# A change to a kernel

A Trainium2 kernel in raw Bass. Each change is traced through the code before it is run; then its result is given, and at the end why.

## The inputs

From the reference program:

~~~python
kernel_name = 'mk_cond_seq_d1_seqx_r2_45b632'
~~~

The reference program's inputs, by name, type and shape:

~~~text
x: float32 [2, 2048, 512]
cond_1024: float32 [2, 512]
L0_cond_Wqkv: float32 [512, 1536]
L0_cond_Wproj: float32 [512, 512]
L0_cond_bproj: float32 [512]
L0_cond_W1: float32 [512, 2048]
L0_cond_b1: float32 [2048]
L0_cond_W2: float32 [2048, 512]
L0_cond_b2: float32 [512]
L0_cond_g1: float32 [512]
L0_cond_be1: float32 [512]
L0_cond_g2: float32 [512]
L0_cond_be2: float32 [512]
L0_cond_Wada: float32 [512, 3072]
L0_cond_bada: float32 [3072]
~~~

## The kernel

This version passes the check below. Parts that the changes do not touch are left out, as marked.

~~~python
from contextlib import ExitStack
import concourse.bass as bass
from concourse import mybir
F32 = mybir.dt.float32
F32R = mybir.dt.float32r
BF16 = mybir.dt.bfloat16
ACT = mybir.ActivationFunctionType
ALU = mybir.AluOpType
AX = mybir.AxisListType
P = 128
BATCH, SEQ, D = 2, 2048, 512
HEADS, HD = 16, 32
# ... lines 13 to 16 left out
CH = 512
NCH = TOK // CH
TT = CH // P
GH = P // HD
NG = BATCH * HEADS // GH
KEYT = SEQ // P
QC = SEQ // CH
# ... lines 24 to 34 left out
def await_count(eng, carrier, sem, value):
    eng.wait_ge(sem, value)
    eng.sem_inc(carrier, 1)
class Common:
    def __init__(self, nc, ctx):
        def sb(name, shape, dt=F32):
            return ctx.enter_context(nc.sbuf_tensor(name, shape, dt))
        def dram(name, shape):
            return nc.dram_tensor(name, shape, F32, kind="Internal").ap()
# ... lines 44 to 57 left out
def wave(eng, body, chunks, peel=2):
# ... lines 59 to 69 left out
def phase_qkv(nc, K, x, cond, wada, bada, vecs, wqkv):
    with ExitStack() as ctx:
        def sb(name, shape, dt=F32):
            return ctx.enter_context(nc.sbuf_tensor(name, shape, dt))
# ... lines 74 to 129 left out
        held = sem("a_wait_carrier")
        block = ctx.enter_context(nc.Block())
        def part(w):
            return slice(w * D, (w + 1) * D)
        @block.sync
        def _(sp):
            sp.dma_start(cnd[:, 0, :], cond).then_inc(v_loaded, 16)
            for at, v in vecs:
                n = v.shape[0] // P
                sp.dma_start(vrow[at:at + n, :], v.rearrange("(t p) -> t p", p=P)).then_inc(v_loaded, 16)
# ... lines 140 to 144 left out
            for w in range(3):
                if w == 1:
                    sp.wait_ge(w_loaded[0], 16)
                sp.dma_start(w_raw[:, :, part(w)], wqkv[:, part(w)].rearrange("(t p) n -> p t n", p=P)).then_inc(w_loaded[w], 16)
            load_x(1, 1)
            with nc.sync.Fori(1, NCH // 2) as i:
                for u in range(2):
                    n = 2 * i + u
                    await_count(sp, held, x_free, n - 1)
                    load_x(n, u)
        @block.gpsimd
        def _(pool):
# ... lines 157 to 165 left out
            nc.gpsimd.tensor_tensor(w_lo[:, :, part(1)], w_raw[:, :, part(1)], raw(w_hi[:, :, part(1)]), ALU.subtract).then_inc(w_split[1], 1)
        @block.scalar
        def _(act):
# ... lines 169 to 172 left out
            for w in range(3):
                act.wait_ge(w_loaded[w], 16)
                nc.scalar.activation(w_hi[:, :, part(w)], w_raw[:, :, part(w)], ACT.Copy).then_inc(w_hi_ready, 1)
# ... lines 176 to 178 left out
            def body(n, u, more):
                if more:
                    std(n + 1)
                for j in range(2 * KT):
                    act.wait_ge(acc_ready, NT * n + j + 1 + 1)
                    nc.scalar.activation(st_hi[:, j // KT, j % KT, :], acc[j % 4][:, :], ACT.Copy).then_inc(hi_ready, 1)
                    if j == KT:
                        store_qk(n, 0)
                store_qk(n, 1)
                act.wait_ge(v_ready, n + 1)
                act.dma_start(K.v[bass.ds(n * CH, CH), :].rearrange("(t p) d -> p t d", p=P),
                              st_v[:, :, :]).then_inc(v_stored, 16)
                for half in range(2):
                    act.wait_ge(qk_stored[half], 32 * (n + 1))
                act.wait_ge(v_stored, 16 * (n + 1))
# ... lines 194 to 200 left out
        def _(dve):
# ... lines 202 to 206 left out
            dve.sem_inc(tp_free, 2)
            dve.sem_inc(acc_free, 4)
# ... lines 209 to 211 left out
            nc.vector.tensor_tensor(cnd[:, 2, :], cnd[:, 1, :], cnd[:, 0, :], ALU.mult).then_inc(silu_r, 1)
# ... lines 213 to 217 left out
            def norm(n, u):
                at = [0]
                def lk(ins):
                    at[0] += 1
                    ins.then_inc(chain, 1)
                    dve.wait_ge(chain, n * CHAINS + at[0])
# ... lines 224 to 227 left out
                dve.sem_inc(held, 1)
# ... lines 229 to 231 left out
                nc.vector.tensor_scalar(ve[:, :], mv[:, :, 1], EPS, None, ALU.add).then_inc(var_ready, 1)
# ... lines 233 to 235 left out
                for t in range(TT):
                    nc.vector.tensor_scalar(xn[:, t, :], xs[:, u, t, :], mv[:, t, 0:1], rstd[:, t:t + 1],
                                            ALU.subtract, ALU.mult).then_inc(xn_ready, 1)
                dve.wait_ge(xn_ready, TT * (n + 1))
                dve.sem_inc(x_free, 1)
            def modulate(n, u, t):
                b = n // (NCH // BATCH)
                dve.wait_ge(tp_ready, n * KT + t + 1 + 1)
                nc.vector.tensor_scalar(y32[:, t % 2, :], tp[t % 2][:, :], aff(b, 0, t), aff(b, 1, t),
                                        ALU.mult, ALU.add).then_inc(tp_free, 1)
# ... lines 246 to 254 left out
            def body(n, u, more):
                if more:
                    norm(n + 1, 1 - u)
                    dve.wait_ge(acc_ready, NT * n + 1)
                for j in range(NT):
                    if more and 0 <= j - AHEAD < KT:
                        modulate(n + 1, 1 - u, j - AHEAD)
                    if j < 2 * KT:
                        dve.wait_ge(hi_ready, 2 * KT * n + j + 1)
                        nc.vector.tensor_tensor(st_lo[:, j // KT, j % KT, :], acc[j % 4][:, :],
                                                raw(st_hi[:, j // KT, j % KT, :]), ALU.subtract).then_inc(acc_free, 1)
                    else:
                        dve.wait_ge(acc_ready, NT * n + j + 1 + 1)
                        ins = nc.vector.tensor_copy(st_v[:, j - 2 * KT, :], acc[j % 4][:, :])
                        ins.then_inc(acc_free, 1)
                dve.wait_ge(acc_free, NT * (n + 1) + 4)
                dve.sem_inc(v_ready, 1)
            def w_low(w):
                dve.wait_ge(w_hi_ready, w + 1)
                nc.vector.tensor_tensor(w_lo[:, :, part(w)], w_raw[:, :, part(w)], raw(w_hi[:, :, part(w)]), ALU.subtract).then_inc(w_split[w], 1)
# ... lines 275 to 290 left out
        def _(pe):
# ... lines 292 to 307 left out
            pe.sem_inc(tp_ready, 1)
            pe.sem_inc(acc_ready, 1)
            def turn(n, t):
                pe.wait_ge(tp_free, n * KT + t + 1)
                if t == 0:
                    pe.wait_ge(xn_ready, TT * (n + 1))
                for s in range(TT):
                    ins = nc.tensor.transpose(tp[t % 2][:, s * P:(s + 1) * P], xn[:, s, t * P:(t + 1) * P], K.ident[:, :])
                ins.then_inc(tp_ready, 1)
            def body(n, u, more):
                pe.wait_ge(xm_ready, 2 * KT * (n + 1))
                for j in range(NT):
                    if more and 0 <= j - AHEAD < KT:
                        turn(n + 1, j - AHEAD)
                    pe.wait_ge(acc_free, NT * n + j + 1)
                    if j % KT == 0:
                        pe.wait_ge(w_split[j // KT], 1)
                    for t in range(KT):
                        if j < 2 * KT:
                            cols = slice(j * P, (j + 1) * P)
                            ops = terms(w_hi[:, t, cols], w_lo[:, t, cols], xm_hi[:, u, t, :], xm_lo[:, u, t, :])
                        else:
                            cols = slice((j - 2 * KT) * P, (j - 2 * KT + 1) * P)
                            ops = terms(xm_hi[:, u, t, cols], xm_lo[:, u, t, cols], w_hi[:, t, 2 * D:], w_lo[:, t, 2 * D:])
                        for k, (a, b) in enumerate(ops):
                            ins = nc.tensor.matmul(acc[j % 4][:, :], a, b, start=(t == 0 and k == 0),
                                                   stop=(t == KT - 1 and k == 2))
                    ins.then_inc(acc_ready, 1)
            for t in range(KT):
# ... lines 337 to 343 stand in the diff
        self.NS = len(self.steps)
        self.NB = self.NS // 2
        self.last = [self.steps.index((pos, (c + 1) * TT - 1)) for pos, c in enumerate(self.order)]
        self.last_block = [s // 2 for s in self.last]
        LATER = 3
        self.batch = [[(pos, h, t, kc, min(CH, (c * TT + t + 1) * P - kc * CH))
# ... lines 350 to 363 stand in the diff
            if kt not in pooled:
                self.released.append(done)
            elif kt == pooled[0]:
                self.released.append(done + 1)
            else:
                done += 1
                self.adds.append(s)
                self.released.append(done)
# ... lines 372 to 391 stand in the diff
    def first_direct(self, s):
        pos, _ = self.steps[s]
        return self.direct(s) and not any(self.direct(r) for r in range(s) if self.steps[r][0] == pos)
    def diagonal(self, s):
        pos, kt = self.steps[s]
        return kt >= self.order[pos] * TT
    def mid(self, s):
        pos, kt = self.steps[s]
        return max(0, kt - self.order[pos] * TT) * P
# ... lines 401 to 416 stand in the diff
    L = Plan()
    ROWS, MROWS = 3 * HD, 3 * HD + 2
    BUF = 5
    RING = 3
# ... lines 421 to 427 stand in the diff
    with ExitStack() as ctx:
        def sb(name, shape, dt=F32):
            return ctx.enter_context(nc.sbuf_tensor(name, shape, dt))
# ... lines 431 to 434 left out
        k_st = sb("k_st", [P, 2, GH, SEQ], F32R)
        q_st = sb("q_st", [P, 2, GH, CH], F32R)
        qx_st = sb("qx_st", [P, 2, GH, CH], F32R)
        v_sb = sb("v_sb", [P, 2, KEYT, P])
        prob = sb("prob", [P, BUF, GH, CH])
        psum_k = sb("psum_k", [P, 2, GH, CH])
        o_raw = sb("o_raw", [P, 2, CH])
# ... lines 442 to 448 stand in the diff
        part = sb("part", [P, 2, MROW, QC])
        mcol = sb("mcol", [P, 2, MROW])
        m_hi = sb("m_hi", [MROW, 2, P], F32R)
        m_lo = sb("m_lo", [MROW, 2, P], F32R)
        st = [pb(f"st{i}", [P, CH]) for i in range(RING)]
        mx = [pb(f"mx{i}", [P, CH]) for i in range(RING)]
        o_ps = pb("o_ps", [P, CH])
        r_ps = pb("r_ps", [P, CH])
        ring = mx + st
        ones_ready = sem("b_ones_ready")
        k_loaded = [[sem(f"b_k_loaded{u}{kc}") for kc in range(QC)] for u in range(2)]
# ... lines 460 to 464 left out
        mx_ready = sem("b_mx_ready")
        mx_free = sem("b_mx_free")
# ... lines 467 to 471 left out
        pool_added = sem("b_pool_added")
        r_ready = sem("b_r_ready")
        r_taken = sem("b_r_taken")
        r_inverted = sem("b_r_inverted")
        r_spread = sem("b_r_spread")
        o_copied = sem("b_o_copied")
        o_done = sem("b_o_done")
        o_stored = [sem(f"b_o_stored{u}") for u in range(2)]
        o_sb_free = sem("b_o_sb_free")
# ... lines 481 to 483 left out
        held = sem("b_wait_carrier")
        held_dve = sem("b_dve_wait_carrier")
# ... lines 486 to 489 left out
        def exp_count(g, tiles):
            return GH * L.NS * g + tiles + 1
        def pv_count(g, steps):
            return L.NS * g + steps + BUF
        def add_count(g, n):
            return L.NA * g + n + L.NA
        def mask_count(g, n):
            return L.ND * g + n
        def item_count(g, n):
# ... lines 499 to 512 stand in the diff
                return g // (HEADS // GH), g % (HEADS // GH)
            def load_k(g, u, kc):
                b, gg = place(g)
                cols = slice(kc * CH, (kc + 1) * CH)
                for row, hl in enumerate((0, 1, 0)):
# ... lines 518 to 520 left out
            def load_queries(g, pos, dst, loaded):
# ... lines 522 to 532 left out
            def store_m_load_q(g, pos):
                load_queries(g, pos, q_st, q_loaded)
                await_count(sp, held, m_ready, 2 * (QC * g + pos + 1))
                for hl, t in enumerate((m_hi, m_lo)):
                    sp.dma_start(K.m[pos, hl, :].rearrange("(r n) -> r n", n=P), raw(t[:, pos % 2, :])).then_inc(m_stored, 16)
                await_count(sp, held, m_stored, 32 * (QC * g + pos + 1) + 64)
# ... lines 539 to 545 stand in the diff
                await_count(sp, held, o_done, QC * g + pos + 1 + 2)
                c = L.order[pos]
                sp.dma_start(K.o[bass.ds(g, 1), :, c * CH:(c + 1) * CH].rearrange("g r n -> (g r) n"),
                             o_sb[:, pos % 2, :]).then_inc(o_stored[pos % 2], 16)
            def stored_o(g, pos):
                await_count(sp, held, o_stored[pos % 2], 16 * (2 * g + pos // 2 + 1))
                sp.sem_inc(o_sb_free, 1)
            sp.sem_inc(m_stored, 64)
            load_qx(0, 0)
            for kc in range(QC)[::-1]:
                load_k(0, 0, kc)
            load_qx(0, 1)
            load_v(0, 0)
# ... lines 559 to 565 stand in the diff
                        load_k(g + 1, 1 - u, kc)
                    await_count(sp, held, pv_done, pv_count(g, 0))
                    load_v(g + 1, 1 - u)
                jobs_done(g, 1)
                load_qx(g, 3)
                store_m_load_q(g, 1)
                jobs_done(g, 2)
                if more:
# ... lines 574 to 597 stand in the diff
            nc.gpsimd.memset(raw(k_st[ROWS:MROWS, :, :, :]), 1.0).then_inc(ones_ready, 1)
            pool.sem_inc(pool_added, L.NA)
            def select(g, s):
                n, m = L.selects.index(s), L.mid(s)
                await_count(pool, held_pool, exp_done, exp_count(g, GH * (s + 1)))
                tri = prob[:, s % BUF, :, m:m + P]
                nc.gpsimd.affine_select(out=tri, in_=tri, compare_op=ALU.is_ge, fill=0.0, base=0,
                                        pattern=[[0, GH], [1, P]], channel_multiplier=-1).then_inc(masked, 1)
            def add(g, s):
                n = L.adds.index(s)
                pos, kt = L.steps[s]
                dst = psum_k[:, pos % 2, :, :]
                pool.wait_ge(exp_done, exp_count(g, GH * (s + 1)))
                if L.diagonal(s):
                    pool.wait_ge(masked, mask_count(g, L.selects.index(s) + 1))
                if kt == L.POOLED[L.order[pos]][1]:
                    pool.wait_ge(r_ready, r_count(g, 1 if pos == 2 else -1))
                    src = prob[:, (s - 1) % BUF, :, :]
                else:
# ... lines 617 to 623 stand in the diff
                    if s - 1 in L.adds:
                        add(g, s - 1)
            per_group(nc.gpsimd, body)
        @block.scalar
        def _(act):
            act.sem_inc(exp_done, 1)
            act.sem_inc(o_done, 2)
            act.sem_inc(o_copied, 1)
            def exps(g, s):
                m = L.mid(s)
                act.wait_ge(pv_done, pv_count(g, s + 1 - BUF))
                n = L.released[s - BUF] if s >= BUF else L.released[s - BUF] - L.NA
                act.wait_ge(pool_added, add_count(g, n))
                for h in range(GH):
                    n = GH * s + h
                    act.wait_ge(st_ready, st_count(g, n + 1))
                    nc.scalar.activation(prob[:, s % BUF, h, m:], st[n % RING][:, m:], ACT.Exp, scale=SCALE).then_inc(exp_done, 1)
            def load_ada(n):
                act.dma_start(ada[:, n % 2, :, :], wada[:, (M0 + n * KT) * P:(M0 + (n + 1) * KT) * P]
                              .rearrange("(t p) n -> p t n", p=P)).then_inc(ada_loaded[n % 2], 16)
            def copy(g, pos):
# ... lines 645 to 651 stand in the diff
                            exps(g, s)
                        elif more:
                            exps(g + 1, s - L.NS)
                        if not more and s in LOAD_AT:
                            n = LOAD_AT.index(s) + 2
                            act.wait_ge(mod_ready, n - 1)
                            load_ada(n)
                    if b - 1 in L.last_block:
                        copy(g, L.last_block.index(b - 1))
# ... lines 661 to 663 left out
            exps(0, 1)
            per_group(nc.scalar, body)
        @block.vector
# ... lines 667 to 691 stand in the diff
                dve.wait_ge(m_ready, 2 * n + 1)
                nc.vector.scalar_tensor_tensor(out=m_lo[:, pos % 2, :], in0=m, scalar=-1.0, in1=raw(m_hi[:, pos % 2, :]),
# ... lines 694 to 732 stand in the diff
            links = [0]
            def link(ins):
                links[0] += 1
                ins.then_inc(chain, 1)
                dve.wait_ge(chain, links[0])
            for b in range(BATCH):
                link(nc.vector.tensor_tensor(K.mod[:, b, M0:M1], mod_ps[:, b, :], K.vcol[:, V_BADA + M0:V_BADA + M1], ALU.add))
                link(nc.vector.tensor_scalar(one_sc[:, b, :], K.mod[:, b, M_SCM:M_SCM + KT], 1.0, None, ALU.add))
                link(nc.vector.tensor_tensor(K.aff2[:, b, 0, :], one_sc[:, b, :], K.vcol[:, V_G2:V_G2 + KT], ALU.mult))
                link(nc.vector.tensor_tensor(K.aff2[:, b, 1, :], one_sc[:, b, :], K.vcol[:, V_BE2:V_BE2 + KT], ALU.mult))
                link(nc.vector.tensor_tensor(K.aff2[:, b, 1, :], K.aff2[:, b, 1, :], K.mod[:, b, M_SHM:M_SHM + KT], ALU.add))
        @block.tensor
        def _(pe):
# ... lines 746 to 752 stand in the diff
                    pe.wait_ge(mcol_ready, QC * g + it + 1)
                    nc.tensor.transpose(out[0:MROW, 0:P], mcol[:, it % 2, :], K.ident[:, :]).then_inc(mx_ready, 1)
                    return
                pos, h, t, kc, w = it
                if it is L.batch[pos][0]:
                    pe.wait_ge(qx_loaded[pos % 2], 48 * (2 * g + pos // 2 + 1))
                if pos == 0 and h == t == 0:
# ... lines 760 to 768 stand in the diff
                if kt == 0:
                    pe.wait_ge(q_loaded[pos % 2], 64 * (2 * g + pos // 2 + 1))
                for h in range(GH):
                    n = GH * s + h
                    pe.wait_ge(exp_done, exp_count(g, before(n)))
                    nc.tensor.matmul(st[n % RING][:, m:], k_st[0:MROWS, u, h, kt * P:(kt + 1) * P],
                                     q_st[0:MROWS, pos % 2, h, m:], start=True, stop=True).then_inc(st_ready, 1)
                    between(h)
            def product(g, u, s):
# ... lines 778 to 782 left out
                if kt == 0:
                    pe.wait_ge(o_copied, QC * g + pos + 1)
                pe.wait_ge(exp_done, exp_count(g, GH * (s + 1)))
                if L.diagonal(s):
                    pe.wait_ge(masked, mask_count(g, L.selects.index(s) + 1))
# ... lines 788 to 791 left out
                if L.direct(s):
                    opens = L.first_direct(s)
                    if opens:
                        pe.wait_ge(r_taken, QC * g + pos + 1)
# ... lines 796 to 801 left out
            def total(g, s, pos):
                if pos == QC - 1:
                    pe.wait_ge(pv_done, pv_count(g, s + 1))
                    pe.sem_inc(r_ready, 1)
                    return
                n = sum(r <= s for r in L.adds)
                pe.wait_ge(pool_added, add_count(g, n))
                for h in range(GH):
                    ins = nc.tensor.matmul(r_ps[h * HD:(h + 1) * HD, :], K.ones[:, 0:HD], psum_k[:, pos % 2, h, :],
                                           start=False, stop=True)
                ins.then_inc(r_ready, 1)
            def modulation(s):
                for n, at in enumerate(MOD_AT):
                    for j in range((s - at) * EACH, min((s - at + 1) * EACH, KT * KT)):
                        if j < 0:
                            continue
# ... lines 818 to 851 stand in the diff
def phase_project(nc, K, x, wproj, bproj):
    with ExitStack() as ctx:
        def sb(name, shape, dt=F32):
            return ctx.enter_context(nc.sbuf_tensor(name, shape, dt))
# ... lines 856 to 905 left out
        held = sem("c_wait_carrier")
        block = ctx.enter_context(nc.Block())
        @block.sync
        def _(sp):
# ... lines 910 to 917 left out
            def store_x2(n, u):
                await_count(sp, held, x2_ready, TT * (n + 1))
                sp.dma_start(K.x2[bass.ds(n * CH, CH), :].rearrange("(t p) d -> p t d", p=P), xs[:, u, :, :]).then_inc(x2_stored[u], 16)
            def body(n, u, left):
                if left > 2:
                    await_count(sp, held, lo_ready, KT * (n + 2))
                    load_o(n + 3, 1 - u)
                if left > 1:
                    await_count(sp, held, xn_ready, TT * (n + 1))
                    await_count(sp, held, x2_stored[u], 16 * (n // 2) + 16)
                    load_x(n + 2, u)
                if left:
                    store_x2(n + 1, 1 - u)
                await_count(sp, held, y_ready, KT * (n + 1) + 2)
                sp.dma_start(K.xm2[:, bass.ds(n * CH, CH)].rearrange("(t p) n -> p t n", p=P), y[:, u, :, :]).then_inc(y_stored[u], 16)
# ... lines 933 to 935 left out
            for u in range(2):
                sp.sem_inc(y_stored[u], 16)
            await_count(sp, held, lo_ready, KT)
# ... lines 939 to 945 left out
        def _(pool):
# ... lines 947 to 950 left out
            def add(n, u):
                pool.wait_ge(x_loaded[u], 16 * (n // 2) + 16)
                for t in range(TT):
                    pool.wait_ge(acc_free, TT * n + t + 1)
                    nc.gpsimd.tensor_tensor(xs[:, u, t, :], gated[:, t, :], xs[:, u, t, :], ALU.add).then_inc(x2_ready, 1)
            def body(n, u, left):
                if left:
                    add(n + 1, 1 - u)
                if left > 2:
                    low(n + 3, 1 - u)
# ... lines 961 to 966 left out
        def _(act):
# ... lines 968 to 977 left out
            def body(n, u, left):
                if left > 2:
                    act.wait_ge(acc_ready, TT * (n + 2))
                    high(n + 3, 1 - u)
                if left:
                    std(n + 1)
# ... lines 984 to 990 left out
        def _(dve):
# ... lines 992 to 997 left out
            for which, m in enumerate((M_GTA, M_GTM)):
                for b in range(BATCH):
                    for t in range(KT):
                        if n >= 2:
                            dve.wait_ge(gate_ready, n - 1)
                        nc.vector.tensor_scalar(diag[:, n % 2, :], K.ident[:, :], K.mod[:, b, m + t:m + t + 1], None,
                                                ALU.mult).then_inc(diag_ready, 1)
# ... lines 1005 to 1013 left out
            dve.sem_inc(y_ready, 2)
# ... lines 1015 to 1019 left out
            def gating(n, u):
                for t in range(TT):
                    dve.wait_ge(acc_ready, TT * n + t + 1)
                    nc.vector.tensor_tensor(gated[:, t, :], acc[t][:, :], of_batch(n, gate, 0, None, slice(None)),
                                            ALU.mult).then_inc(acc_free, 1)
            def norm(n, u):
                at = [0]
                def lk(ins):
                    at[0] += 1
                    ins.then_inc(chain, 1)
                    dve.wait_ge(chain, n * CHAINS + base + at[0])
# ... lines 1031 to 1034 left out
                dve.sem_inc(held, 1)
# ... lines 1036 to 1038 left out
                nc.vector.tensor_scalar(ve[:, :], mv[:, :, 1], EPS, None, ALU.add).then_inc(var_ready, 1)
                dve.wait_ge(sd_ready, n + 1)
                newton_rstd(nc, dve, lk, ve[:, :], sd[:, :], rstd[:, :], tmp[:, :])
                for t in range(TT):
                    nc.vector.tensor_scalar(xn[:, t, :], xs[:, u, t, :], mv[:, t, 0:1], rstd[:, t:t + 1],
                                            ALU.subtract, ALU.mult).then_inc(xn_ready, 1)
            def modulate(n, u):
                dve.wait_ge(y_stored[u], 16 * (n // 2) + 16)
                for t in range(KT):
                    dve.wait_ge(tp_ready, n * KT + t + 1)
                    nc.vector.tensor_scalar(y[:, u, t, :], tp[t % 2][:, :], of_batch(n, K.aff2, None, 0, slice(t, t + 1)),
                                            of_batch(n, K.aff2, None, 1, slice(t, t + 1)), ALU.mult, ALU.add).then_inc(y_ready, 1)
            def body(n, u, left):
                if left:
                    dve.wait_ge(x2_ready, TT * (n + 1))
                    gating(n + 1, 1 - u)
                modulate(n, u)
                if left:
                    norm(n + 1, 1 - u)
# ... lines 1058 to 1061 left out
        def _(pe):
# ... lines 1063 to 1078 left out
            def turn(n, t):
                pe.wait_ge(y_ready, n * KT + t + 1)
                if t == 0:
                    pe.wait_ge(xn_ready, TT * (n + 1))
                for s in range(TT):
                    ins = nc.tensor.transpose(tp[t % 2][:, s * P:(s + 1) * P], xn[:, s, t * P:(t + 1) * P], K.ident[:, :])
                ins.then_inc(tp_ready, 1)
            def body(n, u, left):
                for s in range(TT):
                    for t in range(2 * s, min(2 * s + 2, KT)):
                        turn(n, t)
                    if left > 1:
                        pe.wait_ge(acc_free, TT * (n + 1) + s + 1)
                        project(n + 2, u, s)
# ... lines 1093 to 1098 left out
def phase_mlp(nc, K, w1, w2, b2, out):
    with ExitStack() as ctx:
        def sb(name, shape, dt=F32):
            return ctx.enter_context(nc.sbuf_tensor(name, shape, dt))
# ... lines 1103 to 1106 left out
        PIECE = CH
# ... lines 1108 to 1149 left out
        held = sem("m_wait_carrier")
# ... lines 1151 to 1157 left out
        def _(sp):
            def load_piece(i):
                k, half = i // 4, i % 2 * 2 * P
                src = w1[half:half + 2 * P, k * PIECE:(k + 1) * PIECE] if i % 4 < 2 else \
                    w2[k * CH + half:k * CH + half + 2 * P, :]
                sp.dma_start(staged(i), src.rearrange("(t p) n -> p t n", p=P)).then_inc(w_loaded[i % 2], 16)
# ... lines 1164 to 1171 left out
            for i in range(2, 4 * NP):
                await_count(sp, held, w_split, i - 1)
                load_piece(i)
            await_count(sp, held, w_split, 4 * NP)
            load_x(0)
            def body(n, more):
                if more:
                    await_count(sp, held, xm_split, KT * (n + 1))
                    load_xm(n + 1)
                await_count(sp, held, out_ready, TT * (n + 1))
                sp.dma_start(out[bass.ds(n * CH, CH), :].rearrange("(t p) d -> p t d", p=P), xs[:, :, :]).then_inc(out_stored, 16)
                await_count(sp, held, out_stored, 16 * (n + 1))
                if more:
                    load_x(n + 1)
# ... lines 1186 to 1189 left out
        def _(pool):
            pass
        @block.scalar
        def _(act):
# ... lines 1194 to 1227 left out
        def _(dve):
# ... lines 1229 to 1239 left out
            def finish(n, gate, gated_bias):
                dve.wait_ge(x_loaded, 16 * (n + 1))
                for s in range(TT):
                    nc.vector.tensor_tensor(xs[:, s, :], gated_bias, xs[:, s, :], ALU.add).then_inc(x_ready, 1)
                dve.wait_ge(x_ready, TT * (n + 1))
                for s in range(TT):
                    dve.wait_ge(acc_ready, TT * n + s + 1)
                    nc.vector.tensor_tensor(gated[:, 0, :], acc[s][:, :], gate, ALU.mult).then_inc(acc_free, 1)
                    dve.wait_ge(acc_free, TT * n + s + 1 + TT)
                    nc.vector.tensor_tensor(xs[:, s, :], gated[:, 0, :], xs[:, s, :], ALU.add).then_inc(out_ready, 1)
# ... lines 1250 to 1258 left out
            dve.sem_inc(hid_free, 4)
            dve.sem_inc(g_ready, 2)
            dve.wait_ge(rows_ready, 1)
            for b in range(BATCH):
                nc.vector.tensor_tensor(gbias[:, b, :], acc[0][:, :], K.gate[:, 1, b, :], ALU.mult).then_inc(gbias_ready, 1)
            dve.wait_ge(gbias_ready, BATCH)
            dve.sem_inc(acc_free, TT)
# ... lines 1266 to 1281 left out
        def _(pe):
            pe.sem_inc(used, 4)
# ... lines 1284 to 1286 left out
            def multiply(n, j):
# ... lines 1288 to 1301 left out
                else:
                    pe.wait_ge(acc_ready, TT * (n + 1))
                    pe.sem_inc(used, 1)
# ... lines 1305 to 1339 left out
def kernel(**inputs):
# ... lines 1341 to 1346 left out
    for name in _INS:
        a = _np.ascontiguousarray(inputs[name])
        arrays[f"in_{name}_dram"] = a
        args.append(nc.dram_tensor(f"in_{name}_dram", a.shape, _mybir.dt.from_np(a.dtype), kind="ExternalInput").ap())
    for i, (shape, dtype) in enumerate(_OUTS):
        dt = _mybir.dt.from_np(_np.dtype(dtype))
        args.append(nc.dram_tensor(f"out_{i}_dram", shape, dt, kind="ExternalOutput").ap())
# ... lines 1354 to 1356 left out
~~~

## The check

Each version is built for the chip and then run in the instruction-level simulator with its race detector on. The run must end, and the outputs must be finite and agree with the reference within bounds. A version can fail by a data race, a semaphore race, a deadlock, NaN or inf, wrong values, a read of memory that it has not written, or a refusal by the build. The simulator fills memory that was never written with NaN and refuses most reads of bytes that still belong to an earlier tile.

## Change 1, to the kernel above

~~~diff
--- before.py
+++ after.py
@@ -337,7 +337,7 @@
                 turn(0, t)
             wave(nc.tensor, body, NCH)
 class Plan:
-    POOLED = {3: (0, 1, 2, 4, 5, 6, 7, 9, 10, 11, 12), 2: (0, 1, 2, 4, 5, 6, 7, 8), 1: (0, 1, 2, 4), 0: ()}
+    POOLED = {3: (0, 1, 2, 4, 5, 6, 8, 9, 10, 12), 2: (0, 1, 2, 4, 5, 6, 8, 9), 1: (0, 1, 2, 4), 0: ()}
     def __init__(self):
         self.order = list(range(QC))[::-1]
         self.steps = [(pos, kt) for pos, c in enumerate(self.order) for kt in range((c + 1) * TT)]
@@ -350,14 +350,13 @@
                        for kc in range(c + 1)[::-1] for h in range(GH) for t in range(TT)]
                       for pos, c in enumerate(self.order)]
         self.opening = self.batch[0] + [0]
-        self.items = []
+        work = []
         for pos in (*range(1, QC), 0):
-            start = len(self.items)
-            self.items += self.batch[pos]
+            start = len(work)
+            work += self.batch[pos]
             if pos != 1:
-                self.items.insert(start + (LATER if pos else 0), (pos or QC) - 1)
-        self.items.append(0)
-        self.NI = len(self.items)
+                work.insert(start + (LATER if pos else 0), (pos or QC) - 1)
+        work.append(0)
         self.adds, self.released, done = [], [], 0
         for s, (pos, kt) in enumerate(self.steps):
             pooled = self.POOLED[self.order[pos]]
@@ -372,20 +371,37 @@
         self.NA = done
         self.selects = [s for s in range(self.NS) if self.diagonal(s)]
         self.ND = len(self.selects)
-        weight = [GH * max(self.width(s) / 2.4 + 13, 200) + 1.7 * self.width(s) for s in range(self.NS)]
-        FROM, TO = 2, self.NS - 6
-        span = sum(weight[FROM:TO])
-        price = [200 if isinstance(it, int) else it[4] + 70 for it in self.items]
-        total, spent, at, passed = sum(price), 0, 0, 0
-        self.items_at = [[] for _ in self.steps]
-        for s in range(FROM, TO):
-            passed += weight[s]
-            while at < self.NI - 1 and (spent + price[at] / 2) * span <= passed * total:
-                self.items_at[s].append(at)
+        FROM = -3
+        price = [300 if isinstance(it, int) else it[4] + 70 for it in work]
+        weight = {b: self.load(b) for b in range(1, self.NB + 1)}
+        span, total, spent, at, passed = sum(weight.values()), sum(price), 0, 0, 0
+        self.items, self.items_at = [], {b: [] for b in weight}
+        for t in range(FROM, FROM + self.NB):
+            b = t if t >= 1 else t + self.NB
+            passed += weight[b]
+            while at < len(work) and ((spent + price[at] / 2) * span <= passed * total or t == FROM + self.NB - 1):
+                self.items_at[b].append((t < 1, len(self.items)))
+                self.items.append(work[at])
                 spent += price[at]
                 at += 1
-        self.items_at[TO - 1] += range(at, self.NI - 1)
-        self.items_at[TO].append(self.NI - 1)
+            if self.normed(b) is not None:
+                self.items_at[b].append((t < 1, len(self.items)))
+                self.items.append(("norm", self.normed(b)))
+        self.NI = len(self.items)
+        assert self.NI % 3 == 0
+        self.readied = [0]
+        for it in self.items:
+            self.readied.append(self.readied[-1] + (not self.norm(it)))
+        self.NR = self.readied[-1]
+    def load(self, b):
+        own = [s % self.NS for s in (2 * b, 2 * b + 1)]
+        ns = sum(GH * max(self.width(s) / 2.4 + 13, 200) for s in own)
+        ns += sum(1.67 * self.width(s) * (2 if self.direct(s) else 1) + 170 for s in (2 * b - 2, 2 * b - 1))
+        return ns + 870 * (b - 1 in self.last_block[:-1]) - 500 * (self.normed(b) is not None)
+    def normed(self, b):
+        return next((pos for pos in range(QC) if (self.last_block[pos] + 1) % self.NB + 1 == b), None)
+    def norm(self, it):
+        return not isinstance(it, int) and it[0] == "norm"
     def direct(self, s):
         pos, kt = self.steps[s]
         return kt not in self.POOLED[self.order[pos]]
@@ -401,16 +417,16 @@
     def width(self, s):
         return CH - self.mid(s)
     def slot(self, rank, count):
-        return rank * GH // count
-    def stream(self, s, more):
-        if s >= self.NS:
-            return []
-        return [i for i in self.items_at[s] if more or self.group(0, i) == 0]
+        return rank * 2 * GH // count
+    def stream(self, b, more):
+        return [(d, i) for d, i in self.items_at[b] if more or (d == 0 and self.group(0, i) == 0)]
     def own_until(self):
-        return max(s for s in range(self.NS) if self.stream(s, False))
+        return max(b for b in self.items_at if any(not self.norm(self.items[i]) for d, i in self.stream(b, False)))
     def group(self, g, i):
         it = self.items[i]
         return g + (1 if (it if isinstance(it, int) else it[0]) == 0 else 0)
+    def own(self):
+        return self.through(QC - 1) + 1
     def through(self, pos):
         return self.items.index(self.batch[pos][-1]) + 1
 def phase_attention(nc, K, wada):
@@ -421,7 +437,7 @@
     SQ = 32
     M0, M1 = M_GTA, M_GTM + KT
     EACH = 6
-    first = L.own_until() + 1
+    first = 2 * L.own_until() + 2
     MOD_AT = tuple(first + 3 * n for n in range(4))
     LOAD_AT = (MOD_AT[0] + 3, MOD_AT[1] + 3)
     MROW = GH * TT
@@ -442,7 +458,6 @@
         o_sb = sb("o_sb", [P, 2, CH])
         r_turn = sb("r_turn", [P, CH // SQ, SQ])
         r_inv = sb("r_inv", [P, CH // SQ, 1])
-        r_wide = sb("r_wide", [P, CH])
         unused = sb("unused", [P, 2 * RING, CH], BF16)
         one_sc = sb("b_one_sc", [P, BATCH, KT])
         ada = sb("ada2", [P, 2, KT, KT * P])
@@ -499,14 +514,16 @@
             return len(L.opening) + L.NI * g + n
         def r_count(g, n):
             return QC * g + n + 2
+        def ready_count(g, n):
+            return len(L.opening) + L.NR * g + L.readied[n]
         def before(i):
             return max(0, i - RING + 1)
         def per_group(eng, body):
+            body(0, 0, False, True)
             with eng.Fori(0, NG // 2 - 1) as i:
-                for u in range(2):
-                    body(2 * i + u, u, True)
-            body(NG - 2, 0, True)
-            body(NG - 1, 1, False)
+                body(2 * i + 1, 1, True, True)
+                body(2 * i + 2, 0, True, True)
+            body(NG - 1, 1, True, False)
         @block.sync
         def _(sp):
             def place(g):
@@ -539,7 +556,7 @@
                 sp.dma_start(raw(q_st[ROWS:MROWS, pos % 2, :, :]),
                              K.m[pos, :, :].rearrange("a (h n) -> a h n", h=GH)).then_inc(q_loaded[pos % 2], 16)
             def jobs_done(g, pos):
-                await_count(sp, held, mx_ready, item_count(g, L.through(pos)))
+                await_count(sp, held, mx_ready, ready_count(g, L.through(pos)))
             def steps_done(g, pos):
                 await_count(sp, held, st_ready, st_count(g, GH * (L.last[pos] + 1)))
             def store_o(g, pos):
@@ -559,7 +576,9 @@
             await_count(sp, held, mx_ready, len(L.batch[0]))
             load_qx(0, 2)
             store_m_load_q(0, 0)
-            def body(g, u, more):
+            def body(g, u, after, more):
+                if after:
+                    last_o(g - 1)
                 if more:
                     await_count(sp, held, st_ready, st_count(g, 0))
                     for kc in range(QC)[::-1]:
@@ -574,24 +593,27 @@
                     load_qx(g + 1, 0)
                 steps_done(g, 0)
                 store_m_load_q(g, 2)
-                store_o(g, 0)
                 jobs_done(g, 3)
                 if more:
                     load_qx(g + 1, 1)
+                store_o(g, 0)
                 stored_o(g, 0)
                 steps_done(g, 1)
                 store_m_load_q(g, 3)
                 store_o(g, 1)
+                stored_o(g, 1)
                 if more:
                     jobs_done(g, 0)
                     load_qx(g + 1, 2)
                     steps_done(g, 2)
                     store_m_load_q(g + 1, 0)
-                stored_o(g, 1)
                 store_o(g, 2)
                 stored_o(g, 2)
-                store_o(g, 3)
-                stored_o(g, 3)
+                if not more:
+                    last_o(g)
+            def last_o(g):
+                store_o(g, QC - 1)
+                stored_o(g, QC - 1)
             per_group(nc.sync, body)
         @block.gpsimd
         def _(pool):
@@ -617,7 +639,7 @@
                     pool.wait_ge(pool_added, add_count(g, n))
                     src = dst
                 nc.gpsimd.tensor_tensor(dst, src, prob[:, s % BUF, :, :], ALU.add).then_inc(pool_added, 1)
-            def body(g, u, more):
+            def body(g, u, after, more):
                 for s in range(L.NS):
                     if s in L.selects:
                         select(g, s)
@@ -645,7 +667,7 @@
                 act.wait_ge(pv_done, pv_count(g, L.last[pos] + 1))
                 act.wait_ge(o_done, QC * g + pos + 1)
                 nc.scalar.activation(o_raw[:, pos % 2, :], o_ps[:, :], ACT.Copy).then_inc(o_copied, 1)
-            def body(g, u, more):
+            def body(g, u, after, more):
                 for b in range(1, L.NB + 1):
                     for s in (2 * b, 2 * b + 1):
                         if s < L.NS:
@@ -667,25 +689,25 @@
         def _(dve):
             dve.sem_inc(mx_free, 2)
             dve.sem_inc(r_taken, 1)
-            def item(g, pre, it, bank, spare):
+            def item(g, pre, ready, it, bank, spare):
                 if isinstance(it, int):
-                    return turn(g, pre, it, bank)
+                    return turn(g, ready, it, bank)
                 pos, h, t, kc, w = it
                 most = part[:, pos % 2, h * TT + t, kc:kc + 1]
                 if kc == L.order[pos]:
-                    await_count(dve, held_dve, mx_ready, pre + 1)
+                    await_count(dve, held_dve, mx_ready, ready + 1)
                     nc.vector.tensor_tensor_reduce(spare[:, 0:w], bank[:, 0:w], K.mask_row[:, CH - w:], 1.0, LOWEST,
                                                    ALU.add, ALU.max, most).then_inc(mx_free, 1)
                 else:
-                    dve.wait_ge(mx_ready, pre + 1)
+                    dve.wait_ge(mx_ready, ready + 1)
                     nc.vector.tensor_reduce(most, bank[:, 0:w], AX.X, ALU.max).then_inc(mx_free, 1)
                 if it is L.batch[pos][-1]:
                     dve.wait_ge(mx_free, pre + 1 + 2)
                     nc.vector.tensor_reduce(mcol[:, pos % 2, :], part[:, pos % 2, :, 0:L.order[pos] + 1],
                                             AX.X, ALU.max).then_inc(mcol_ready, 1)
-            def turn(g, pre, pos, bank):
+            def turn(g, ready, pos, bank):
                 n = QC * g + pos
-                dve.wait_ge(mx_ready, pre + 1)
+                dve.wait_ge(mx_ready, ready + 1)
                 dve.wait_ge(m_stored, 32 * n + 32)
                 m = bank[0:MROW, 0:P]
                 nc.vector.tensor_scalar(m_hi[:, pos % 2, :], m, -1.0, None, ALU.mult).then_inc(m_ready, 1)
@@ -694,39 +716,47 @@
                                                op0=ALU.mult, op1=ALU.subtract).then_inc(m_ready, 1)
                 dve.wait_ge(m_ready, 2 * n + 2)
                 dve.sem_inc(mx_free, 1)
-            def normal(g, pos, part):
+            def turn_sums(g, pos):
+                dve.wait_ge(r_ready, r_count(g, pos + 1))
+                nc.vector.transpose(r_turn[:, :, :].rearrange("p b i -> p (b i)"), r_ps[:, :]).then_inc(r_taken, 1)
+            def normalise(g, pos, bank):
                 n = QC * g + pos
-                if part == 0:
-                    dve.wait_ge(r_ready, r_count(g, pos + 1))
-                    nc.vector.transpose(r_turn[:, :, :].rearrange("p b i -> p (b i)"), r_ps[:, :]).then_inc(r_taken, 1)
-                elif part == 1:
-                    dve.wait_ge(r_taken, n + 2)
-                    nc.vector.reciprocal(r_inv[:, :, :], r_turn[:, :, 0:1]).then_inc(r_inverted, 1)
-                elif part == 2:
-                    dve.wait_ge(r_inverted, n + 1)
-                    nc.vector.transpose(r_wide[:, :].rearrange("p (b i) -> p b i", i=SQ),
-                                        r_inv[:, :, :].broadcast_to([P, CH // SQ, SQ])).then_inc(r_spread, 1)
-                elif part == 3:
-                    dve.wait_ge(r_spread, n + 1)
-                    dve.wait_ge(o_copied, n + 2)
-                    dve.wait_ge(o_sb_free, n + 1)
-                    nc.vector.tensor_tensor(o_sb[:, pos % 2, :], o_raw[:, pos % 2, :], r_wide[:, :],
-                                            ALU.mult).then_inc(o_done, 1)
-            def body(g, u, more):
+                dve.wait_ge(r_taken, n + 2)
+                nc.vector.reciprocal(r_inv[:, :, :], r_turn[:, :, 0:1]).then_inc(r_inverted, 1)
+                dve.wait_ge(r_inverted, n + 1)
+                nc.vector.transpose(bank[:, :].rearrange("p (b i) -> p b i", i=SQ),
+                                    r_inv[:, :, :].broadcast_to([P, CH // SQ, SQ])).then_inc(r_spread, 1)
+                dve.wait_ge(r_spread, n + 1)
+                dve.wait_ge(o_copied, n + 2)
+                dve.wait_ge(o_sb_free, n + 1)
+                nc.vector.tensor_tensor(o_sb[:, pos % 2, :], o_raw[:, pos % 2, :], bank[:, :], ALU.mult).then_inc(o_done, 1)
+                dve.wait_ge(o_done, n + 1 + 2)
+            def slot(g, d, i, pos_group):
+                it, pre, bank = L.items[i], item_count(g + d, i), mx[i % RING]
+                if not L.norm(it):
+                    return item(L.group(g + d, i), pre, ready_count(g + d, i), it, bank, unused[:, i % RING, :])
+                dve.wait_ge(mx_free, pre + 2)
+                if pos_group is not None:
+                    normalise(pos_group, it[1], bank)
+                dve.sem_inc(mx_free, 1)
+            def body(g, u, after, more):
                 for b in range(1, L.NB + 1):
-                    items = L.stream(2 * b, more) + L.stream(2 * b + 1, more)
-                    ending = [p for p in range(QC - 1) if L.last_block[p] + 2 == b]
-                    for k in range(max(len(items), 6 if ending else 0)):
-                        if ending and k >= 2:
-                            normal(g, ending[0], k - 2)
-                        if k < len(items):
-                            i = items[k]
-                            item(L.group(g, i), item_count(g, i), L.items[i], mx[i % RING], unused[:, i % RING, :])
-                for k in range(4):
-                    normal(g, QC - 1, k)
+                    for d, i in L.stream(b, more):
+                        slot(g, d, i, g if b > 1 else g - 1 if after else None)
+                    if not more and b > L.own_until() and L.normed(b) is not None:
+                        dve.wait_ge(mx_free, item_count(g, L.own()) + 2)
+                        normalise(g, L.normed(b), mx[1])
+                    if b - 1 in L.last_block:
+                        turn_sums(g, L.last_block.index(b - 1))
+                if not more:
+                    normalise(g, QC - 1, mx[1])
             dve.sem_inc(o_sb_free, 2)
             for j, it in enumerate(L.opening):
-                item(0, j, it, ring[j % len(ring)], unused[:, j % len(ring), :])
+                item(0, j, j, it, ring[j % len(ring)], unused[:, j % len(ring), :])
+            for b in range(1, L.NB + 1):
+                for d, i in L.stream(b, True):
+                    if d:
+                        slot(-1, d, i, None)
             per_group(nc.vector, body)
             dve.wait_ge(mod_ready, (M1 - M0) // KT)
             mod_ps = mx[0][:, 0:(M1 - M0) * BATCH].rearrange("p (m b) -> p b m", b=BATCH)
@@ -746,7 +776,7 @@
             pe.sem_inc(st_ready, 1)
             pe.sem_inc(pv_done, BUF)
             pe.sem_inc(r_ready, 2)
-            def item(g, u, pre, it, out, free):
+            def item(g, u, it, out, free):
                 if not isinstance(free, int) or free > 0:
                     pe.wait_ge(mx_free, free)
                 if isinstance(it, int):
@@ -760,9 +790,12 @@
                     pe.wait_ge(k_loaded[u][kc], 48 * (g // 2 + 1))
                 nc.tensor.matmul(out[:, 0:w], qx_st[0:ROWS, pos % 2, h, t * P:(t + 1) * P],
                                  k_st[0:ROWS, u, h, kc * CH:kc * CH + w], start=True, stop=True).then_inc(mx_ready, 1)
-            def stream_item(g, u, i):
-                mine = L.group(0, i) == 0
-                item(L.group(g, i), u if mine else 1 - u, item_count(g, i), L.items[i], mx[i % RING], item_count(g, before(i)) + 2)
+            def stream_items(g, u, b, more, at):
+                found = L.stream(b, more)
+                for rank, (d, i) in enumerate(found):
+                    if L.slot(rank, len(found)) in at and not L.norm(L.items[i]):
+                        turned = (d + L.group(0, i)) % 2
+                        item(L.group(g + d, i), 1 - u if turned else u, L.items[i], mx[i % RING], item_count(g + d, i))
             def scores(g, u, s, between=lambda h: None):
                 pos, kt = L.steps[s]
                 m = L.mid(s)
@@ -818,34 +851,36 @@
                         if j == 0:
                             pe.wait_ge(ada_loaded[n % 2], 16 * (n // 2 + 1))
                         if n == j == 0:
-                            pe.wait_ge(mx_free, item_count(NG - 1, L.through(QC - 1) + 1) + 2)
+                            pe.wait_ge(mx_free, item_count(NG - 1, L.own()) + 2)
                         m, t = j // KT, j % KT
                         ins = nc.tensor.matmul(mx[0][:, (n * KT + m) * BATCH:(n * KT + m + 1) * BATCH],
                                                ada[:, n % 2, t, m * P:(m + 1) * P], K.cond_t[:, t, :],
                                                start=(t == 0), stop=(t == KT - 1))
                         if j == KT * KT - 1:
                             ins.then_inc(mod_ready, 1)
-            def body(g, u, more):
+            def body(g, u, after, more):
                 for b in range(1, L.NB + 1):
-                    for s in (2 * b, 2 * b + 1):
-                        items = L.stream(s, more)
+                    for e in range(2):
+                        s = 2 * b + e
                         def between(h):
-                            for rank, i in enumerate(items):
-                                if L.slot(rank, len(items)) == h:
-                                    stream_item(g, u, i)
+                            stream_items(g, u, b, more, (GH * e + h,))
                         if s < L.NS:
                             scores(g, u, s, between)
                         elif more:
-                            scores(g + 1, 1 - u, s - L.NS)
+                            scores(g + 1, 1 - u, s - L.NS, between)
                     for s in (2 * b - 2, 2 * b - 1):
                         product(g, u, s)
                     if not more:
                         for s in (2 * b, 2 * b + 1):
                             modulation(s)
             for j, it in enumerate(L.opening):
-                item(0, 0, j, it, ring[j % len(ring)], (j - len(ring) + 1 + 2) * (j >= len(ring)))
+                item(0, 0, it, ring[j % len(ring)], (j - len(ring) + 1 + 2) * (j >= len(ring)))
             pe.wait_ge(mx_free, len(L.opening) + 2)
             pe.wait_ge(ones_ready, 1)
+            early = [(i, it) for i, it in enumerate(L.items) if any((True, i) in found for found in L.items_at.values())]
+            for i, it in early:
+                if not L.norm(it):
+                    item(0, 0, it, mx[i % RING], item_count(0, i))
             scores(0, 0, 0)
             scores(0, 0, 1)
             per_group(nc.tensor, body)
~~~

### Trace

1. The diff, in order:
- `POOLED` for 3 and 2: other key tiles are summed on Pool.
- `work` replaces `self.items`. `items_at` is now keyed by block and holds `(wrapped, index)` pairs, and `self.items` gains `("norm", pos)` entries. `readied`, `NR`, `load`, `normed`, `norm` and `own` are new.
- `slot`, `stream` and `own_until` work by block.
- `first` is now `2 * own_until + 2`. `r_wide` is gone, and an `mx` bank takes its role.
- `ready_count` is split from `item_count`. `per_group` peels the first group and passes `after`.
- sync: `jobs_done` uses `ready_count`, and the position 3 store moves to the next group.
- vector: `turn_sums`, `normalise`, `slot`, an early loop and a new `body`. tensor: `stream_items`, early items, and a `mx_free` wait of `item_count(g + d, i)`.

2. Does `assert self.NI % 3 == 0` hold? A batch has 16(c+1) items: batch[1] 48, batch[2] 32, batch[3] 16, batch[0] 64, 160 in all. Four turns and four norms make NI = 168 = 3·56. NR = 164, and the opening is 65 items. The assert holds, and `mx[i % RING]` stays in step across groups.

3. Where do the norms fall? The steps are 16, 12, 8 and 4 long, so NS = 40 and NB = 20. `last` = 15, 27, 35, 39 and `last_block` = 7, 13, 17, 19. `normed` gives position 0 at b = 9, 1 at 15, 2 at 19 and 3 at 1. The loop over t from -3 to 16 visits b = 17, 18, 19, 20, 1, ..., 16. Only b = 17 to 20 are wrapped, so the norms at 1, 9 and 15 have d = False and the one at 19 has d = True.

4. Do the ring waits match? `mx_free` starts at 2. Item i reuses the bank of item i-3, so it needs 2 + 65 + NI·g + (i-2) = `item_count(g, i)`, which is the new wait. A norm at i waits for `pre + 2`, meaning all i earlier entries are released, then increments once. Item i+3 waits for pre + 3, the value after that increment. PE cannot overwrite the bank during `normalise`, because that function ends with `dve.wait_ge(o_done, n + 1 + 2)`.

5. Do the early items match? PE first waits for `len(L.opening) + 2` = 67. Early item 0 then asks 65, item 2 asks 67, and item 3 asks 68, after item 0 is released. DVE's early loop visits the same wrapped entries with `slot(-1, d, i, None)`, so g + d = 0. The norm among them only increments. Counts agree.

6. Is `ready_count` right? PE increments `mx_ready` once per non-norm item, and `readied` skips norms. For item i the wait is 65 + 164·g + readied[i] + 1, its own increment. This agrees.

7. `r_ps`: `first_direct` waits for `r_taken` >= QC·g + pos + 1. For position 1 in group 0 that is 2, given by the seed and `turn_sums(0, 0)` at the end of b = 8. The opening product is step 19 in b = 10. For the next group's position 0 it is step 3 in b = 2, after `turn_sums` at b = 20. No cycle here.

8. `o_raw` and `o_sb`: copying position 2 at b = 18 needs `o_done` for position 0, normalised at b = 9. Normalising position 1 at b = 15 needs the previous position 3 stored, which `last_o(g - 1)` does first in the next sync body. `r_inv` and `r_turn` are reused only after `r_inverted` and `o_done` waits. The middle groups close.

9. Now the last group, `body(NG - 1, 1, True, False)`. Where do this group's own items end? With the weights by hand: b = 17, 18, 19, 20 weigh about 4078, 4197, 4433, 3432, sum 16140. b = 1 to 9 weigh about 3360, 4715, 3860, 4715, 3860, 4610, 4078, 4302, 3360. The span is about 81890. Prices: batch[1] 24864, batch[2] 15552, batch[3] 6240, batch[0] 34176, turns 1200, total 82032. Own work (batches 1 to 3 and turns 1 to 3) is 47556, 58%. The passed weight is about 45340 after b = 7, 49640 after b = 8 and 53000 after b = 9. So own items end inside b = 8 and `own_until()` is 8. `first` = 18 and `MOD_AT` = 18, 21, 24, 27, which fits 40 steps.

10. Which entries does `stream(9, False)` return? The filter is `d == 0 and self.group(0, i) == 0`. The batch[0] items at b = 9 have group 1 and drop out. For `("norm", 0)`, `group` tests `it[0] == 0`, which is `"norm" == 0`, false, so it returns 0. The norm has d = False and therefore stays. `own_until` excludes norms by `not self.norm(...)`, but `stream` does not.

11. What does DVE do with it? `slot(g, d, i, g)` computes `pre = item_count(g + d, i)`, and i counts every batch[0] item placed in the tail of b = 8 and in b = 9. By the weights that is about 5500/582, some nine to eleven items. Then `dve.wait_ge(mx_free, pre + 2)` runs. In this group those batch[0] items were filtered out for both DVE and PE, so their increments never happened.

12. Can another line raise `mx_free`? All the printed increments sit on vector: the seed of 2, the reductions, the turn and the norm. DVE is stopped at this wait, so nothing behind it on that queue can raise the count. The value is short by the number of skipped items, for ever.

13. Does rounding in step 9 matter? If the b = 9 norm fell before the end of own work, the b = 15 norm would still meet the case. Its d is False, and by t = 15 about 94% of the work is placed against the 58% own share. It would wait for even more skipped items. The following `if not more and b > L.own_until() and L.normed(b) is not None` would normalise the same position again, so the streamed copy is surplus, and it is reached first.

14. What follows elsewhere? DVE never does `normalise(7, 0)`, so `o_done` stalls. SP stops at `store_o(g, 0)`, ACT stops at the position 2 copy, and the run cannot end. This is one engine waiting on its own count, independent of timing.

15. Remaining places, briefly. DVE's spread transpose writes fp32 into PSUM, where the Trainium skill allows VectorE 4-byte writes. The final multiply reads `o_raw` from SBUF and one PSUM input, within the limit of one PSUM tensor input. Removing `r_wide` frees space. The `POOLED` lists keep a direct tile before each position's total (step 3, 19, 31), so `start=False` follows an opening.

16. Weighing: groups before the last show no unordered access in the printed lines. The norm kept by `stream(9, False)` is certain on every schedule. The forecast is that the kernel builds and then hangs in the last attention group, with DVE waiting on `mx_free`.

Verdict before the run: it deadlocks (chance of passing: 4 in 100).

### Result

The version deadlocked.

~~~text
DeadlockException: Deadlock detected!
simulate(): machine quiescent with 41 timeline(s) still parked — deadlock:
  core 0 I-14094: parked on SemWait { wait: SyncWait { sync_type: semaphore, id: 159, ant_name: Some("b_r_taken"), wait_mode: sem_ge_imm, wait_value: Some(31), wait_reg: None }, receive_overhead_ns: 29 }
  core 0 I-2673: parked on SemWait { wait: SyncWait { sync_type: semaphore, id: 163, ant_name: Some("b_o_done"), wait_mode: sem_ge_imm, wait_value: Some(31), wait_reg: None }, receive_overhead_ns: 0 }
  core 0 I-3372: parked on SemWait { wait: SyncWait { sync_type: semaphore, id: 154, ant_name: Some("b_exp_done"), wait_mode: sem_ge_imm, wait_value: Some(1261), wait_reg: None }, receive_overhead_ns: 8 }
  core 0 I-5928: parked on SemWait { wait: SyncWait { sync_type: semaphore, id: 153, ant_name: Some("b_st_ready"), wait_mode: sem_ge_imm, wait_value: Some(1258), wait_reg: None }, receive_overhead_ns: 8 }
  core 0 I-5930: parked on Devi
~~~

## Trying a fix

Steps 10 to 12 found it. `b_o_done` 31 is SP's `store_o(7, 0)`; `b_r_taken` 31 is PE opening position 2, needing `turn_sums(7, 1)` behind DVE's stuck norm. The message is cut before `mx_free`. `stream` must drop norms beyond `own()`, leaving them to the existing tail branch.

~~~diff
--- before.py
+++ after.py
@@ -420,5 +420,5 @@
         return rank * 2 * GH // count
     def stream(self, b, more):
-        return [(d, i) for d, i in self.items_at[b] if more or (d == 0 and self.group(0, i) == 0)]
+        return [(d, i) for d, i in self.items_at[b] if more or (d == 0 and i < self.own())]
     def own_until(self):
         return max(b for b in self.items_at if any(not self.norm(self.items[i]) for d, i in self.stream(b, False)))
~~~

The norm at block 1 stays, since its index is below `own()`; those at 9 and 15 drop, and the tail branch waits for `item_count(g, L.own()) + 2`, exactly what DVE has released. Turn 3 directly follows the last own batch item inside block 8, so `own()` is exact. `own_until()` stays 8. The remaining risk is a second fault in the last group's tail, which has never run, such as sharing `mx[1]` or the final stores. Chance of passing: 85 in 100.

The patched version gave wrong values.

~~~text
output 0 (2, 2048, 512): relative error 2.828e-02 (under 2e-2 is asked for); farthest at (0, 1146, 186): 0.01863265037536621 for -1.8848437070846558
~~~

### A second try, on top of the first

The first cause was right: the deadlock is gone, and a fault that it hid now shows. Row 1146 belongs to query chunk 2 (rows 1024 to 1535), and to its first 128 rows. The change put 9 into `POOLED[2]`. That tile is diagonal, with `mid` = (9 - 8)·128 = 128, so `exps` writes only `prob[..., 128:]`. `add` still sums `prob[:, s % BUF, :, :]` whole. Columns 0 to 127 hold tile 4, written five steps before in the same buffer and itself pooled, so those rows' denominators count tile 4 twice. The order is sound, hence no race. Earlier pooled diagonal tiles (12, 8, 4) had `mid` 0. A repair has to add written columns only; slicing from `L.mid(s)` does so and keeps the new `POOLED` split and its weights.

~~~diff
--- before.py
+++ after.py
@@ -639,5 +639,6 @@
                     pool.wait_ge(pool_added, add_count(g, n))
                     src = dst
-                nc.gpsimd.tensor_tensor(dst, src, prob[:, s % BUF, :, :], ALU.add).then_inc(pool_added, 1)
+                m = L.mid(s)
+                nc.gpsimd.tensor_tensor(dst[:, :, m:], src[:, :, m:], prob[:, s % BUF, :, m:], ALU.add).then_inc(pool_added, 1)
             def body(g, u, after, more):
                 for s in range(L.NS):
~~~

For every pooled tile except 9 of chunk 2, `m` is 0 and the instruction is unchanged. For tile 9, `src` is `dst`, so columns below 128 keep the sum already held, which is right because the tile lies above the diagonal there. No semaphore count or space total moves. The failing row lies exactly in the affected range, which supports the cause; a further small value fault elsewhere is the remaining risk. Chance of passing: 94 in 100.

The patched version passed the check.

The run confirms that both faults are gone: the last group ends and the values agree. It did not test the second hunk without the first, and the patched version was not run on a chip. Both hunks cure, add no wait and keep the new `POOLED` split. One place stays fragile: a norm placed after `own()` inside block `own_until()` would be dropped by `stream`, while `b > L.own_until()` skips it too. Here the nearest norm is one block later.

## Why change 1 failed

In `slot`, `pre` counts every entry before `i`, so a kept entry needs all its predecessors to have run. Before the change the list held only batch items and turns, for which `group` was a sound filter.

A reused buffer holds this step's data only where this step wrote it. `add` could read the full width while each pooled diagonal tile had `mid` 0.

A chip would meet both: the hang follows from semaphore counts alone, the double count from ordered reads of old bytes.

The trace in hindsight. The forecast of the first run was right; steps 10 to 12 decided it.
Step 11, "about 5500/582, some nine to eleven items", is false: batch[0] opens with its diagonal pieces, priced 198, 326, 454 and 582, and about fifteen fit.
Step 14, "ACT stops at the position 2 copy", is false: that copy is at b = 18, and ACT parks earlier, on step 34's first tile, because PE stops at product 31.
Other printed counts (168, 164, 47556, `own_until()` 8) recount.
Step 15 looked at `POOLED` only for a direct tile before each total and missed the new diagonal tile 9, which the first try's run then exposed. The first try's forecast looked for a hidden fault in the last group's tail; it sat in `add`, in all groups. The patched version slices that add from `m`.

To carry over. When a filtered last trip keeps entries whose waits count by list position, check that every kept entry's predecessors are also kept, especially entries of a new kind that the filter's test was not written for. When a table gains a member, check that each user of it reads only what that member writes.
